# A change to a kernel

A Trainium2 kernel in raw Bass. Each change is traced through the code before it is run; then its result is given, and at the end why.

## The inputs

From the reference program:

~~~python
kernel_name = 'mk_sandwich_d1_jaxref_r4_8b3aa0'
~~~

The reference program's inputs, by name, type and shape:

~~~text
L0_attn_x: float32 [4, 1024, 256]
L0_attn_Wq: float32 [256, 256]
L0_attn_bq: float32 [256]
L0_attn_Wk: float32 [256, 256]
L0_attn_bk: float32 [256]
L0_attn_Wv: float32 [256, 256]
L0_attn_bv: float32 [256]
L0_attn_Wp: float32 [256, 256]
L0_attn_bp: float32 [256]
L0_ffn_w1_w: float32 [1024, 256]
L0_ffn_w1_s: float32 [1024]
L0_ffn_w2_w: float32 [1024, 256]
L0_ffn_w2_s: float32 [1024]
L0_ffn_h1_w: float32 [1024, 1024]
L0_ffn_h1_s: float32 [1024]
L0_ffn_h2_w: float32 [1024, 1024]
L0_ffn_h2_s: float32 [1024]
L0_ffn_w3_w: float32 [256, 1024]
L0_ffn_w3_s: float32 [256]
~~~

## The kernel

This version passes the check below. Parts that the changes do not touch are left out, as marked.

~~~python
from contextlib import ExitStack
from dataclasses import dataclass
import concourse.bass as bass
from concourse import mybir
F32 = mybir.dt.float32
F32R = mybir.dt.float32r
BF16 = mybir.dt.bfloat16
I32 = mybir.dt.int32
ACT = mybir.ActivationFunctionType
ALU = mybir.AluOpType
AX = mybir.AxisListType
P = 128
BATCH, SEQ, DIM = 4, 1024, 256
HEADS, HEAD_DIM = 16, 16
HIDDEN = 1024
TOKENS = BATCH * SEQ
BLK = 512
BLOCKS = TOKENS // BLK
TILES = BLK // P
CT = DIM // P
HT = HIDDEN // P
QUAD = 4
QUADS = BATCH * HEADS // QUAD
ST = SEQ // P
QROWS = QUAD * HEAD_DIM
STACK = 6 * HEAD_DIM
STACK_M = STACK + 3
EPS = 1e-5
SCALE = HEAD_DIM ** -0.5
HEADROOM, BOUND_LIMIT = 40, 60
NORMS_LIMIT = (BOUND_LIMIT / SCALE) ** 2
NORMS_MARGIN = 1.05
LOW_BITS = 0xFFF
Q_PART = [0, 0, 1, 1, 0, 2]
K_PART = [0, 1, 0, 1, 2, 0]
W1_AT, W2_AT = 0, CT * HIDDEN
H1_AT = 2 * CT * HIDDEN
H2_AT = H1_AT + HT * HIDDEN
W3_AT = H2_AT + HT * HIDDEN
W_ALL = W3_AT + HT * DIM
W_CHUNK = W_ALL // QUADS
S1_AT, S2_AT, SH1_AT, SH2_AT, S3_AT, S_ALL = 0, HT, 2 * HT, 3 * HT, 4 * HT, 4 * HT + CT
@dataclass
class Constants:
# ... lines 45 to 47 left out
    scales: object
    ident: object
    spread: object
    gather: object
# ... lines 52 to 57 stand in the diff
        dram[name] = nc.dram_tensor(name, shape, dt, kind="Internal").ap()
        return dram[name]
    q_scr = scratch("q_scr", (3, BATCH * DIM, SEQ), BF16)
    k_scr = scratch("k_scr", (3, BATCH * DIM, SEQ), BF16)
    v_scr = scratch("v_scr", (QUADS * P, ST, P), F32)
# ... lines 63 to 69 stand in the diff
            signs=sb("signs", [P, 4, CT, DIM], F32R),
# ... lines 71 to 73 left out
            ident=sb("ident", [P, P], F32),
            spread=sb("spread", [HEADS, CT, P], F32),
            gather=sb("gather", [P, 2 * CT, 2 * HEADS], BF16),
            eps=sb("eps", [P, 1], F32),
# ... lines 78 to 94 stand in the diff
    v_rows = v_scr.rearrange("(b q p) s n -> b q p s n", p=P, q=HEADS // QUAD)
    with ExitStack() as ctx:
        def sb(name, shape, dt):
            return ctx.enter_context(nc.sbuf_tensor(name, shape, dt))
        def sem(name):
            return ctx.enter_context(nc.semaphore(name))
        x_in = [sb(f"x_in{u}", [P, TILES, DIM], F32) for u in range(2)]
        x_norm = [sb(f"x_norm{u}", [P, TILES, DIM], F32) for u in range(2)]
        x_hi = [sb(f"x_hi{u}", [P, CT, BLK], F32R) for u in range(2)]
        x_lo = [sb(f"x_lo{u}", [P, CT, BLK], F32R) for u in range(2)]
        qkv = sb("qkv", [P, 3 * CT, BLK], F32)
# ... lines 106 to 111 stand in the diff
        v_aug = [sb(f"v_aug{u}", [P, TILES, HEADS, 2 * HEAD_DIM], F32) for u in range(2)]
        stats = sb("stats", [P, TILES, 6], F32)
        mean_var = sb("mean_var", [P, TILES, 2], F32)
        std = sb("std", [P, TILES], F32)
# ... lines 116 to 122 stand in the diff
        stats_seen = sem("stats_seen")
# ... lines 124 to 139 left out
        aug_set = sem("aug_set")
        square_done = sem("square_done")
        norms_done = sem("norms_done")
        norms_read = sem("norms_read")
# ... lines 144 to 147 left out
        summed = sem("summed")
# ... lines 149 to 166 stand in the diff
                sp.dma_start(x_in[u][:, :, :], x_blk[n]).then_inc(x_loaded[u], 16)
            def first(b, u, n):
                load(0, 0)
                sp.dma_start(w_tr[:, :, :, :], attn_wT).then_inc(tr_loaded, 16)
                sp.dma_start(w_nat[:, :, :], attn_w).then_inc(nat_loaded, 16)
                sp.dma_start(bias[:, :], attn_b).then_inc(small_loaded, 16)
                load(1, 1)
                sp.dma_start(const.scales[:, :], ffn_s).then_inc(small_loaded, 16)
            def body(b, last):
                for u in range(2):
# ... lines 177 to 187 left out
                    for q in range(HEADS // QUAD):
                        sp.dma_start(v_rows[b, q, :, TILES * u:TILES * (u + 1), :],
                                     v_aug[u][:, :, QUAD * q:QUAD * (q + 1), :]
                                     .rearrange("p t h n -> p t (h n)")).then_inc(stored[u], 16)
            first(0, 0, 0)
            with sp.Fori(0, BATCH - 1) as b:
                body(b, False)
# ... lines 195 to 200 stand in the diff
                dve.wait_ge(x_loaded[u], 16 * (b + 1))
# ... lines 202 to 204 left out
                dve.sem_inc(stats_seen, 1)
# ... lines 206 to 218 left out
            def parts(b, u, n):
                dve.wait_ge(qk_copied, QK * (n + 1))
                dve.wait_ge(stored[u], 16 * (STORES * b + 1))
# ... lines 222 to 224 left out
                dve.tensor_tensor(rest[:, :, :], qkv[:, 0:QK, :], part[0][u][:, :, :],
# ... lines 226 to 232 stand in the diff
            def first(b, u, n):
# ... lines 234 to 239 left out
                dve.tensor_scalar(alpha[:, :], abs_sum[:, :], 1.0 / DIM, None, ALU.mult).then_inc(alpha_done, 1)
                low_of_x(b, u, n)
# ... lines 242 to 267 stand in the diff
            pool.affine_select(out=gather[:, :, :], in_=gather[:, :, :], compare_op=ALU.is_ge, fill=0.0,
                               base=HEAD_DIM - 1, pattern=[[-P, QK], [HEAD_DIM, 2 * HEADS]],
                               channel_multiplier=-1).then_inc(filled, 1)
            pool.sem_inc(low_done, 1)
            pool.sem_inc(rest_done, 1)
            pool.sem_inc(vT_done, 1)
# ... lines 274 to 282 stand in the diff
                    pool.wait_ge(high_done, n + 1)
                    pool.wait_ge(norms_done, n + 1)
                    pool.tensor_tensor(square[:, :, :], part[0][u][:, :, :], part[0][u][:, :, :],
                                       ALU.mult).then_inc(square_done, 1)
                    pool.wait_ge(mid_done, n + 1)
                    pool.wait_ge(stored[u], 16 * (STORES * b + 1))
# ... lines 289 to 291 left out
        def _(act):
# ... lines 293 to 311 left out
            def first(b, u, n):
# ... lines 313 to 319 left out
                act.wait_ge(aug_set, 4)
            def body(now, ahead):
                if ahead:
                    std_of(*ahead)
                copy_qkv(*now)
                copy_v(*now)
# ... lines 326 to 336 stand in the diff
                                         x_norm[u][:, t, c * P:(c + 1) * P], ident[:, :])
                i.then_inc(xT_done, 1)
            def project_x(b, u, n):
# ... lines 340 to 347 stand in the diff
                        i = pe.matmul(qkv_ps[:, m, :], w, x_lo[u][:, c, :], start=False, stop=(c == CT - 1))
                    i.then_inc(qkv_done, 1)
# ... lines 350 to 357 left out
            def sum_squares(b, u, n):
                pe.wait_ge(square_done, n + 1)
                for m in range(QK):
# ... lines 361 to 602 stand in the diff
                            pe.wait_ge(probs_ready, g * N + ((2, 3, 1)[a] if a < 3 else a + 1))
                            for tb in range(2):
                                i = pe.matmul(s_ps[a % 3][:, tb * BLK:(tb + 1) * BLK],
# ... lines 606 to 625 stand in the diff
                            act.activation(probs[s % 2][j][:, :], s_ps[a % 3][:, :], ACT.Exp,
# ... lines 627 to 643 stand in the diff
    x_blk = x.rearrange("b (h t p) c -> (b h) p t c", p=P, t=TILES)
    o_blk = out.rearrange("b (h t p) c -> (b h) p t c", p=P, t=TILES)
    y_blk = y_scr.rearrange("(b c a d) t -> b c a d t", b=BATCH, c=CT, d=2 * HEAD_DIM)
    y_heads = y_scr.rearrange("(b h d) t -> b h d t", b=BATCH, d=2 * HEAD_DIM)
    with ExitStack() as ctx:
        def sb(name, shape, dt):
            return ctx.enter_context(nc.sbuf_tensor(name, shape, dt))
        def sem(name):
            return ctx.enter_context(nc.semaphore(name))
# ... lines 653 to 661 left out
        h_hi = [sb(f"h_hi{a}", [P, HT, BLK], F32R) for a in range(2)]
        h_lo = [sb(f"h_lo{a}", [P, HT, BLK], F32R) for a in range(2)]
# ... lines 664 to 669 left out
        std = sb("ln_std", [P, TILES], F32)
# ... lines 671 to 673 left out
        side = ctx.enter_context(nc.psum_tensor("side_ps", [P, CT, BLK], F32))
# ... lines 675 to 717 left out
        L2_AT, L3_AT, OUT_AT = 2 * HT, 3 * HT, 4 * HT
# ... lines 719 to 733 left out
        def ln_out(f):
            return 3 * f + 4 if not isinstance(f, int) or f < BLOCKS - 1 else 3 * f + 2
        block = ctx.enter_context(nc.Block())
# ... lines 737 to 772 left out
        def _(pe):
# ... lines 774 to 802 left out
            def turn_out(f):
                turn_back(oT, (oT_copied, CT * (f + 1)), oT_turned)
# ... lines 805 to 811 left out
            def wide(i, t0, w_at, width, ms, hi, lo, done_before):
                for k in range(HT):
                    if done_before is not None:
                        pe.wait_ge(h_lo_done, done_before + k + 1)
                    for m in ms:
                        if k == 0:
                            wait_bank(pe, i, t0 + m)
                        tile(i, t0 + m, w_at, width, m, [(k, k == HT - 1)], hi, lo)
# ... lines 820 to 824 left out
            def step(i, u, ahead, behind):
                pe.wait_ge(x2_lo_done, i + 1)
                for n in range(HT):
# ... lines 828 to 852 stand in the diff
            pe.wait_ge(bits_done, 1)
            pe.transpose(side[0:1, 0, 0:P], top_row_bits[:, :], ident[:, :]).then_inc(bits_turned, 1)
# ... lines 855 to 863 left out
        def _(act):
            def ln_std(n):
                act.wait_ge(ln_var_done, TILES * (n + 1))
                act.activation(std[:, :], mean_var[:, :, 1], ACT.Sqrt, bias=eps[:, :]).then_inc(ln_std_done, 1)
            def high_of_y(t):
                act.wait_ge(y_done, t + 1)
                act.wait_ge(proj_done, t)
                act.activation(y_hi[:, :, :], y[:, :, :], ACT.Copy).then_inc(y_hi_done, 1)
# ... lines 872 to 879 left out
            def high_of_x1(t):
                act.wait_ge(x2T_done, t + 1)
                act.activation(x2_hi[:, :, :], side[:, :, :], ACT.Copy).then_inc(x2_hi_done, 1)
# ... lines 883 to 899 left out
            def step(i, u, ahead, behind):
                t = i + 1
                for n in range(HT):
                    act.wait_ge(tile_done, NT * i + 2 * n + 1)
                    if n >= 3:
                        act.wait_ge(prod_done, HT * i + n - 2)
                    else:
                        act.wait_ge(prod_done, HT * i)
                    act.activation(gate[n % 3][:, :], bank_of(2 * n)[:, :], ACT.Silu,
# ... lines 909 to 930 stand in the diff
                    act.activation(oT[:, m, :], bank_of(OUT_AT + m)[:, :], ACT.Copy,
# ... lines 932 to 936 left out
        def _(dve):
# ... lines 938 to 951 left out
            def inverse_sums(t):
                dve.wait_ge(y_loaded, 16 * (CT + 1) * (t + 1))
                dve.wait_ge(spread_done, t)
                dve.reciprocal(rsum[:, :], sums[:, :]).then_inc(rsum_done, 1)
            def divide_y(t):
                dve.wait_ge(spread_done, t + 1)
                dve.tensor_tensor(y[:, :, :], side[:, :, :], y[:, :, :], ALU.mult).then_inc(y_done, 1)
                dve.wait_ge(y_hi_done, t + 1)
                dve.wait_ge(y_done, t + 1)
                dve.tensor_tensor(y_lo[:, :, :], y[:, :, :], y_hi[:, :, :].bitcast(F32),
                                  ALU.subtract).then_inc(y_lo_done, 1)
# ... lines 963 to 975 left out
            def low_of_x1(t):
                dve.wait_ge(x2_hi_done, t + 1)
                dve.tensor_tensor(x2_lo[:, :, :], side[:, :, :], x2_hi[:, :, :].bitcast(F32),
                                  ALU.subtract).then_inc(x2_lo_done, 1)
            def out_stats(f):
                dve.wait_ge(oT_turned, f + 1)
                ln_stats(ln_out(f), side_t)
            def out_sum(f, u):
                ln_norm(ln_out(f), o_sb, side_t, o_norm)
                dve.wait_ge(o_norm, TILES * (f + 1))
                dve.tensor_tensor(o_sb[:, :, :], o_sb[:, :, :], x1[u][:, :, :], ALU.add).then_inc(o_done, 1)
# ... lines 987 to 1003 left out
            def step(i, u, ahead, behind):
                t = i + 1
                for n in range(HT):
                    dve.wait_ge(gate_done, HT * i + n + 1)
                    dve.wait_ge(tile_done, NT * i + 2 * n + 2)
                    dve.wait_ge(h_lo_done, 3 * HT * i + n - 2 if n > 2 else 3 * HT * i)
                    dve.scalar_tensor_tensor(hid[n % 3][:, :], bank_of(2 * n + 1)[:, :],
                                             scales[:, S2_AT + n:S2_AT + n + 1], gate[n % 3][:, :],
# ... lines 1012 to 1034 stand in the diff
            dve.wait_ge(bits_turned, 1)
            dve.tensor_reduce(top_bits[:, :], side[0:1, 0, 0:P], AX.X, ALU.max).then_inc(bits_done, 1)
            dve.wait_ge(bits_done, 2)
            dve.tensor_scalar(any_low[:, :], top_bits[:, :], 0.0, None, ALU.is_gt).then_inc(bits_done, 1)
# ... lines 1039 to 1052 left out
    attn_b = [np.asarray(a) for a in (L0_attn_bq, L0_attn_bk, L0_attn_bv, L0_attn_bp)]
    ffn = [np.asarray(a) for a in (L0_ffn_w1_w, L0_ffn_w2_w, L0_ffn_h1_w, L0_ffn_h2_w, L0_ffn_w3_w)]
    ffn_s = [np.asarray(a) for a in (L0_ffn_w1_s, L0_ffn_w2_s, L0_ffn_h1_s, L0_ffn_h2_s, L0_ffn_w3_s)]
# ... lines 1056 to 1068 left out
    layer(nc, out=out, **ins)
    r = run_bass_kernel_spmd(nc, [arrays], core_ids=[0])
    return r.results[0]["out"]
~~~

## The check

Each version is built for the chip and then run in the instruction-level simulator with its race detector on. The run must end, and the outputs must be finite and agree with the reference within bounds. A version can fail by a data race, a semaphore race, a deadlock, NaN or inf, wrong values, a read of memory that it has not written, or a refusal by the build. The simulator fills memory that was never written with NaN and refuses most reads of bytes that still belong to an earlier tile.

## Change 1, to the kernel above

~~~diff
--- before.py
+++ after.py
@@ -52,6 +52,22 @@
     eps: object
     top_norms: object
     wide_range: object
+@dataclass
+class Quads:
+    q: object
+    k: object
+    v: object
+    loaded: object
+def load_stacks(sp, q_scr, k_scr, q, k, g, done):
+    for i in range(6):
+        at = slice(i * HEAD_DIM, (i + 1) * HEAD_DIM)
+        for st, scr, s in ((q, q_scr, Q_PART[i]), (k, k_scr, K_PART[i])):
+            sp.dma_start(st[at, :, :], scr[s, bass.ds(g * QROWS, QROWS), :]
+                         .rearrange("(j d) t -> d j t", d=HEAD_DIM)).then_inc(done, 16)
+def load_quad(sp, q_scr, k_scr, v_scr, quads, g, u):
+    load_stacks(sp, q_scr, k_scr, quads.q[u], quads.k[u], g, quads.loaded[u])
+    sp.dma_start(quads.v[u][:, :, :], v_scr[bass.ds(g * P, P), :, :]).then_inc(quads.loaded[u], 16)
+QUAD_LOADS = 6 * 2 + 1
 def layer(nc, x, attn_w, attn_wT, attn_b, ffn_w, ffn_s, out):
     dram = {}
     def scratch(name, shape, dt):
@@ -63,7 +79,9 @@
     m_scr = scratch("m_scr", (3, BATCH * HEADS, SEQ), BF16)
     y_scr = scratch("y_scr", (QUADS * P, SEQ), F32)
     w_scr = scratch("w_scr", (P, W_ALL), F32)
-    with ExitStack() as keep:
+    with ExitStack() as keep, ExitStack() as until_ffn:
+        def right(name, shape, dt):
+            return until_ffn.enter_context(nc.sbuf_tensor(name, shape, dt, side="right"))
         def sb(name, shape, dt):
             return keep.enter_context(nc.sbuf_tensor(name, shape, dt))
         c = Constants(
@@ -78,17 +96,23 @@
             top_norms=sb("top_norms", [2 * HEADS, BLOCKS], F32),
             wide_range=sb("wide_range", [1, 1], I32),
         )
-        project(nc, x, attn_w, attn_wT, attn_b, ffn_s, c, q_scr, k_scr, v_scr)
-        bound_scores(nc, c, m_scr)
-        row_maxima(nc, c, q_scr, k_scr, m_scr)
+        quads = Quads(
+            q=[right(f"q_st{u}", [STACK_M, QUAD, SEQ], BF16) for u in range(2)],
+            k=[right(f"k_st{u}", [STACK_M, QUAD, SEQ], BF16) for u in range(2)],
+            v=[right(f"v_st{u}", [P, ST, P], F32) for u in range(2)],
+            loaded=[keep.enter_context(nc.semaphore(f"quad_loaded{u}")) for u in range(2)],
+        )
+        project(nc, x, attn_w, attn_wT, attn_b, ffn_s, c, q_scr, k_scr, v_scr, m_scr, quads)
         W = sb("W", [P, W_ALL], F32R)
         w_bits = sb("w_bits", [P, QUADS], F32)
-        attention(nc, q_scr, k_scr, v_scr, m_scr, y_scr, ffn_w, w_scr, W, w_bits)
+        attention(nc, c, q_scr, k_scr, v_scr, m_scr, y_scr, ffn_w, w_scr, W, w_bits, quads)
+        until_ffn.close()
         tail_ffn(nc, x, y_scr, c, W, w_bits, out)
-def project(nc, x, attn_w, attn_wT, attn_b, ffn_s, const, q_scr, k_scr, v_scr):
+def project(nc, x, attn_w, attn_wT, attn_b, ffn_s, const, q_scr, k_scr, v_scr, m_scr, quads):
     signs, alpha, bias, ident, eps, gather = (const.signs, const.alpha, const.bias, const.ident, const.eps,
                                               const.gather)
     QK = 2 * CT
+    ROWS = BATCH * HEADS
     x_blk = x.rearrange("b (h t p) c -> (b h) p t c", p=P, t=TILES)
     q_rows = q_scr.rearrange("s (b c p) t -> s b p c t", p=P, c=CT)
     k_rows = k_scr.rearrange("s (b c p) t -> s b p c t", p=P, c=CT)
@@ -106,6 +130,13 @@
         rest = sb("rest", [P, QK, BLK], F32)
         part = [[sb(f"part{s}{u}", [P, QK, BLK], BF16) for u in range(2)] for s in range(3)]
         square = sb("square", [P, QK, BLK], BF16)
+        top = sb("top_of_blocks", [2 * HEADS, 1], F32)
+        top_qk = sb("top_qk", [1, 2], F32)
+        product = sb("product", [1, 1], F32)
+        bound = sb("bound", [1, 1], F32)
+        ones = sb("ones", [1, ROWS], F32)
+        zeros = sb("zeros", [ROWS, SEQ], BF16)
+        shift = sb("shift", [ROWS, SEQ], BF16)
         w_nat = sb("w_nat", [P, 4 * CT, DIM], F32)
         w_tr = sb("w_tr", [P, 4, CT, DIM], F32)
         abs_sum = sb("abs_sum", [P, 4 * CT], F32)
@@ -116,7 +147,9 @@
         rstd = sb("rstd", [P, TILES], F32)
         xT_ps = ctx.enter_context(nc.psum_tensor("xT_ps", [P, CT, BLK], F32))
         qkv_ps = ctx.enter_context(nc.psum_tensor("qkv_ps", [P, 3 * CT, BLK], F32))
-        norm_ps = qkv_ps[0:2 * HEADS, 2, :]
+        norm_ps = xT_ps[0:2 * HEADS, 0, :]
+        top_ps = xT_ps[0:1, 0, 0:2 * HEADS]
+        bound_ps = xT_ps[0:ROWS, 1, 0:1]
         vT_ps = qkv_ps[:, 0:2, :].rearrange("p a (t c) -> p (a t) c", c=DIM)
         x_loaded = [sem(f"x_loaded{u}") for u in range(2)]
         stats_done = sem("stats_done")
@@ -149,18 +182,26 @@
         alpha_done = sem("alpha_done")
         eps_set = sem("eps_set")
         filled = sem("filled")
+        ident_set = sem("ident_set")
+        bound_set = sem("bound_set")
+        top_done = sem("top_done")
+        top_turned = sem("top_turned")
+        product_done = sem("product_done")
+        root_done = sem("root_done")
+        bound_spread = sem("bound_spread")
+        shift_done = sem("shift_done")
+        shift_stored = sem("shift_stored")
         stored = [sem(f"stored{u}") for u in range(2)]
         STORES = 3 * 2 + HEADS // QUAD
         MT = 3 * CT
         block = ctx.enter_context(nc.Block())
         def blocks(eng, first, body):
             first(0, 0, 0)
+            body((0, 0, 0), (0, 1, 1))
             with eng.Fori(0, BATCH - 1) as b:
-                body((b, 0, 2 * b), (b, 1, 2 * b + 1))
                 body((b, 1, 2 * b + 1), (b + 1, 0, 2 * b + 2))
-            b = BATCH - 1
-            body((b, 0, 2 * b), (b, 1, 2 * b + 1))
-            body((b, 1, 2 * b + 1), None)
+                body((b + 1, 0, 2 * b + 2), (b + 1, 1, 2 * b + 3))
+            body((BATCH - 1, 1, BLOCKS - 1), None)
         @block.sync
         def _(sp):
             def load(n, u):
@@ -195,6 +236,12 @@
             body(BATCH - 1, True)
             for u in range(2):
                 sp.wait_ge(stored[u], 16 * (STORES * BATCH + 1))
+            for u in range(2):
+                load_quad(sp, q_scr, k_scr, v_scr, quads, u, u)
+            sp.wait_ge(shift_done, 1)
+            for s, src in enumerate((shift, zeros, zeros)):
+                sp.dma_start(m_scr[s], src[:, :]).then_inc(shift_stored, 16)
+            sp.wait_ge(shift_stored, 48)
         @block.vector
         def _(dve):
             def normalise(b, u, n):
@@ -226,7 +273,7 @@
                                   ALU.subtract).then_inc(rest_done, 1)
                 dve.wait_ge(rest_done, n + 2)
                 dve.tensor_copy(part[1][u][:, :, :], rest[:, :, :]).then_inc(mid_done, 1)
-            def top_norm(b, u, n):
+            def top_norm(n):
                 dve.wait_ge(norms_done, n + 2)
                 dve.tensor_reduce(const.top_norms[:, bass.ds(n, 1)], norm_ps, AX.X, ALU.max)\
                     .then_inc(norms_read, 1)
@@ -242,26 +289,46 @@
             def body(now, ahead):
                 if ahead:
                     normalise(*ahead)
+                n = now[2]
+                if not isinstance(n, int) or n:
+                    top_norm(n - 1)
                 parts(*now)
                 if ahead:
                     low_of_x(*ahead)
-                top_norm(*now)
             blocks(dve, first, body)
+            top_norm(BLOCKS - 1)
+            dve.wait_ge(norms_read, BLOCKS)
+            dve.tensor_reduce(top[:, :], const.top_norms[:, :], AX.X, ALU.max).then_inc(top_done, 1)
+            dve.wait_ge(top_turned, 1)
+            dve.tensor_reduce(top_qk[:, :], top_ps.rearrange("a (s h) -> a s h", s=2), AX.X,
+                              ALU.max).then_inc(top_done, 1)
+            dve.wait_ge(top_done, 2)
+            dve.tensor_scalar(product[:, :], top_qk[:, 0:1], top_qk[:, 1:2], NORMS_MARGIN, ALU.mult,
+                              ALU.mult).then_inc(product_done, 1)
+            dve.wait_ge(product_done, 1)
+            dve.tensor_scalar(const.wide_range[:, :], product[:, :], NORMS_LIMIT, None, ALU.is_gt)
+            dve.wait_ge(bound_spread, 1)
+            dve.tensor_scalar(shift[:, :], zeros[:, :], bound_ps, HEADROOM / SCALE, ALU.subtract,
+                              ALU.add).then_inc(shift_done, 1)
         @block.gpsimd
         def _(pool):
             pool.memset(ident[:, :], 0.0).then_inc(filled, 1)
+            pool.wait_ge(filled, 1)
+            pool.affine_select(out=ident[:, :], in_=ident[:, :], compare_op=ALU.not_equal, fill=1.0,
+                               base=0, pattern=[[-1, P]], channel_multiplier=1).then_inc(ident_set, 1)
+            for u in range(2):
+                pool.memset(v_aug[u][:, :, :, HEAD_DIM:HEAD_DIM + 1], 1.0).then_inc(aug_set, 1)
+                pool.memset(v_aug[u][:, :, :, HEAD_DIM + 1:], 0.0).then_inc(aug_set, 1)
+            pool.memset(gather[:, :, :], 1.0).then_inc(filled, 1)
             pool.memset(const.spread[:, :, :], 1.0).then_inc(filled, 1)
-            pool.memset(gather[:, :, :], 1.0).then_inc(filled, 1)
             pool.wait_ge(filled, 3)
-            pool.affine_select(out=ident[:, :], in_=ident[:, :], compare_op=ALU.not_equal, fill=1.0,
-                               base=0, pattern=[[-1, P]], channel_multiplier=1).then_inc(filled, 1)
             pool.affine_select(out=const.spread[:, :, :], in_=const.spread[:, :, :], compare_op=ALU.is_ge,
                                fill=0.0, base=0, pattern=[[P, CT], [1, P]],
                                channel_multiplier=-HEAD_DIM).then_inc(filled, 1)
             pool.affine_select(out=gather[:, :, :], in_=gather[:, :, :], compare_op=ALU.is_ge, fill=0.0,
                                base=0, pattern=[[P, QK], [-HEAD_DIM, 2 * HEADS]],
                                channel_multiplier=1).then_inc(filled, 1)
-            pool.wait_ge(filled, 6)
+            pool.wait_ge(filled, 5)
             pool.affine_select(out=const.spread[:, :, :], in_=const.spread[:, :, :], compare_op=ALU.is_ge,
                                fill=0.0, base=HEAD_DIM - 1, pattern=[[-P, CT], [-1, P]],
                                channel_multiplier=HEAD_DIM).then_inc(filled, 1)
@@ -274,9 +341,13 @@
             pool.sem_inc(norms_done, 1)
             for u in range(2):
                 pool.sem_inc(stored[u], 16)
+            pool.memset(ones[:, :], 1.0).then_inc(bound_set, 1)
+            pool.memset(zeros[:, :], 0.0).then_inc(bound_set, 1)
+            pool.wait_ge(filled, 7)
+            pool.wait_ge(bound_set, 2)
             for u in range(2):
-                pool.memset(v_aug[u][:, :, :, HEAD_DIM:HEAD_DIM + 1], 1.0).then_inc(aug_set, 1)
-                pool.memset(v_aug[u][:, :, :, HEAD_DIM + 1:], 0.0).then_inc(aug_set, 1)
+                pool.memset(quads.k[u][STACK:STACK_M, :, :], 1.0).then_inc(bound_set, 1)
+                pool.wait_ge(bound_set, 3 + u)
             with pool.Fori(0, BATCH) as b:
                 for u in range(2):
                     n = 2 * b + u
@@ -326,11 +397,15 @@
                 if ahead:
                     high_of_x(*ahead)
             blocks(act, first, body)
+            act.wait_ge(product_done, 1)
+            act.activation(bound[:, :], product[:, :], ACT.Sqrt).then_inc(root_done, 1)
         @block.tensor
         def _(pe):
             def turn_x(b, u, n):
                 pe.wait_ge(norm_done, TILES * (n + 1))
                 pe.wait_ge(lo_done, n)
+                if not isinstance(n, int) or n >= 2:
+                    pe.wait_ge(norms_read, n - 1)
                 for t in range(TILES):
                     for c in range(CT):
                         i = pe.transpose(xT_ps[:, c, t * P:(t + 1) * P],
@@ -340,8 +415,6 @@
                 pe.wait_ge(lo_done, n + 1)
                 pe.wait_ge(aug_done, n)
                 for m in range(MT):
-                    if m == 2:
-                        pe.wait_ge(norms_read, n)
                     for c in range(CT):
                         w = signs[:, m // CT, c, (m % CT) * P:(m % CT + 1) * P]
                         pe.matmul(qkv_ps[:, m, :], w, x_hi[u][:, c, :], start=(c == 0), stop=False)
@@ -361,242 +434,144 @@
                     i = pe.matmul(norm_ps, gather[:, m, :], square[:, m, :], start=(m == 0), stop=(m == QK - 1))
                 i.then_inc(norms_done, 1)
             def first(b, u, n):
-                pe.wait_ge(filled, 8)
+                pe.wait_ge(ident_set, 1)
                 turn_x(b, u, n)
                 pe.wait_ge(signs_done, 1)
                 project_x(b, u, n)
+                pe.wait_ge(filled, 7)
             def body(now, ahead):
                 if ahead:
                     turn_x(*ahead)
                 turn_v(*now)
+                if ahead:
+                    project_x(*ahead)
                 sum_squares(*now)
-                if ahead:
-                    project_x(*ahead)
             blocks(pe, first, body)
-def bound_scores(nc, const, m_scr):
-    ROWS = BATCH * HEADS
-    with (nc.sbuf_tensor("top_of_blocks", [2 * HEADS, 1], F32) as top,
-          nc.sbuf_tensor("top_qk", [1, 2], F32) as top_qk,
-          nc.sbuf_tensor("product", [1, 1], F32) as product,
-          nc.sbuf_tensor("bound", [1, 1], F32) as bound,
-          nc.sbuf_tensor("ones", [1, ROWS], F32) as ones,
-          nc.sbuf_tensor("zeros", [ROWS, SEQ], BF16) as zeros,
-          nc.sbuf_tensor("shift", [ROWS, SEQ], BF16) as shift,
-          nc.psum_tensor("top_ps", [1, 2 * HEADS], F32) as top_ps,
-          nc.psum_tensor("bound_ps", [ROWS, 1], F32) as bound_ps,
-          nc.semaphore("bd_set") as bd_set, nc.semaphore("bd_top") as bd_top,
-          nc.semaphore("bd_turned") as bd_turned, nc.semaphore("bd_product") as bd_product,
-          nc.semaphore("bd_root") as bd_root, nc.semaphore("bd_spread") as bd_spread,
-          nc.semaphore("bd_shift") as bd_shift, nc.semaphore("bd_stored") as bd_stored,
-          nc.Block() as block):
-        @block.gpsimd
-        def _(pool):
-            pool.memset(ones[:, :], 1.0).then_inc(bd_set, 1)
-            pool.memset(zeros[:, :], 0.0).then_inc(bd_set, 1)
-        @block.vector
-        def _(dve):
-            dve.tensor_reduce(top[:, :], const.top_norms[:, :], AX.X, ALU.max).then_inc(bd_top, 1)
-            dve.wait_ge(bd_turned, 1)
-            dve.tensor_reduce(top_qk[:, :], top_ps[:, :].rearrange("a (s h) -> a s h", s=2), AX.X,
-                              ALU.max).then_inc(bd_top, 1)
-            dve.wait_ge(bd_top, 2)
-            dve.tensor_scalar(product[:, :], top_qk[:, 0:1], top_qk[:, 1:2], NORMS_MARGIN, ALU.mult,
-                              ALU.mult).then_inc(bd_product, 1)
-            dve.wait_ge(bd_product, 1)
-            dve.tensor_scalar(const.wide_range[:, :], product[:, :], NORMS_LIMIT, None, ALU.is_gt)
-            dve.wait_ge(bd_spread, 1)
-            dve.wait_ge(bd_set, 2)
-            dve.tensor_scalar(shift[:, :], zeros[:, :], bound_ps[:, 0:1],
-                              HEADROOM / SCALE, ALU.subtract, ALU.add).then_inc(bd_shift, 1)
-        @block.scalar
-        def _(act):
-            act.wait_ge(bd_product, 1)
-            act.activation(bound[:, :], product[:, :], ACT.Sqrt).then_inc(bd_root, 1)
-        @block.tensor
-        def _(pe):
-            pe.wait_ge(bd_top, 1)
-            pe.transpose(top_ps[:, :], top[:, :], const.ident[0:2 * HEADS, 0:2 * HEADS]).then_inc(bd_turned, 1)
-            pe.wait_ge(bd_root, 1)
-            pe.wait_ge(bd_set, 2)
-            pe.matmul(bound_ps[:, :], ones[:, :], bound[:, :], start=True, stop=True).then_inc(bd_spread, 1)
-        @block.sync
-        def _(sp):
-            sp.wait_ge(bd_shift, 1)
-            for s, src in enumerate((shift, zeros, zeros)):
-                sp.dma_start(m_scr[s], src[:, :]).then_inc(bd_stored, 16)
-            sp.wait_ge(bd_stored, 48)
-def row_maxima(nc, const, q_scr, k_scr, m_scr):
-    rows = m_scr.rearrange("s h (i p) -> (h i) s p", p=P)
+            pe.wait_ge(top_done, 1)
+            pe.transpose(top_ps, top[:, :], ident[0:2 * HEADS, 0:2 * HEADS]).then_inc(top_turned, 1)
+            pe.wait_ge(root_done, 1)
+            pe.wait_ge(bound_set, 2)
+            pe.matmul(bound_ps, ones[:, :], bound[:, :], start=True, stop=True).then_inc(bound_spread, 1)
+def attention(nc, const, q_scr, k_scr, v_scr, m_scr, y_scr, ffn_w, w_scr, W, w_bits, quads):
+    m_rows = m_scr.rearrange("s h (i p) -> (h i) s p", p=P)
+    q_st, k_st, v_st, loaded = quads.q, quads.k, quads.v, quads.loaded
     with ExitStack() as ctx:
         def sb(name, shape, dt):
             return ctx.enter_context(nc.sbuf_tensor(name, shape, dt))
         def sem(name):
             return ctx.enter_context(nc.semaphore(name))
-        q_st = sb("q_st", [STACK, QUAD, SEQ], BF16)
-        k_st = sb("k_st", [STACK, QUAD, SEQ], BF16)
-        top = sb("top", [P, QUAD * ST], F32)
-        neg = sb("neg", [QUAD * ST, P], F32)
-        left = sb("left", [QUAD * ST, P], F32)
-        left2 = sb("left2", [QUAD * ST, P], F32)
-        m_part = sb("m_part", [QUAD * ST, 3, P], BF16)
-        s_ps = [ctx.enter_context(nc.psum_tensor(f"s_ps{i}", [P, SEQ], F32)) for i in range(3)]
-        t_ps = ctx.enter_context(nc.psum_tensor("t_ps", [QUAD * ST, P], F32))
-        loaded = sem("mx_loaded")
-        scored = sem("mx_scored")
-        reduced = sem("mx_reduced")
-        turned = sem("mx_turned")
-        stepped = sem("mx_stepped")
-        stored = sem("mx_stored")
-        block = ctx.enter_context(nc.Block())
         N = QUAD * ST
-        @block.sync
-        def _(sp):
-            wide = sp.value_load(const.wide_range[:, :], min_val=0, max_val=1)
-            with sp.If(wide):
-                with sp.Fori(0, QUADS) as g:
-                    sp.wait_ge(turned, g + 1)
-                    for i in range(6):
-                        at = slice(i * HEAD_DIM, (i + 1) * HEAD_DIM)
-                        for st, scr, s in ((q_st, q_scr, Q_PART[i]), (k_st, k_scr, K_PART[i])):
-                            sp.dma_start(st[at, :, :], scr[s, bass.ds(g * QROWS, QROWS), :]
-                                         .rearrange("(j d) t -> d j t", d=HEAD_DIM)).then_inc(loaded, 16)
-                    sp.wait_ge(stepped, 6 * (g + 1) + 1)
-                    sp.dma_start(rows[bass.ds(g * N, N), :, :], m_part[:, :, :]).then_inc(stored, 16)
-                sp.wait_ge(stored, 16 * (QUADS + 1))
-        @block.scalar
-        def _(act):
-            for s in (turned, stepped, reduced):
-                act.sem_inc(s, 1)
-            act.sem_inc(stored, 16)
-        @block.tensor
-        def _(pe):
-            wide = pe.value_load(const.wide_range[:, :], min_val=0, max_val=1)
-            with pe.If(wide):
-                with pe.Fori(0, QUADS) as g:
-                    pe.wait_ge(loaded, 16 * 12 * (g + 1))
-                    for a in range(N):
-                        j, t = divmod(a, ST)
-                        if a >= 3:
-                            pe.wait_ge(reduced, g * N + a - 1)
-                        else:
-                            pe.wait_ge(reduced, g * N + 1)
-                        for h in range(2):
-                            i = pe.matmul(s_ps[a % 3][:, h * BLK:(h + 1) * BLK], q_st[:, j, t * P:(t + 1) * P],
-                                          k_st[:, j, h * BLK:(h + 1) * BLK], start=True, stop=True)
-                        i.then_inc(scored, 1)
-                    pe.wait_ge(reduced, (g + 1) * N + 1)
-                    pe.wait_ge(stepped, 6 * g + 1)
-                    pe.transpose(t_ps[:, :], top[:, :], const.ident[:, :]).then_inc(turned, 1)
-        @block.vector
-        def _(dve):
-            wide = dve.value_load(const.wide_range[:, :], min_val=0, max_val=1)
-            with dve.If(wide):
-                with dve.Fori(0, QUADS) as g:
-                    dve.wait_ge(turned, g + 1)
-                    for a in range(N):
-                        dve.wait_ge(scored, g * N + a + 1)
-                        dve.tensor_reduce(top[:, a:a + 1], s_ps[a % 3][:, :], AX.X, ALU.max).then_inc(reduced, 1)
-                    dve.wait_ge(turned, g + 2)
-                    dve.wait_ge(stored, 16 * (g + 1))
-                    k = 6 * g + 1
-                    dve.tensor_scalar(neg[:, :], t_ps[:, :], -1.0, None, ALU.mult).then_inc(stepped, 1)
-                    dve.wait_ge(stepped, k + 1)
-                    dve.tensor_copy(m_part[:, 0, :], neg[:, :]).then_inc(stepped, 1)
-                    dve.wait_ge(stepped, k + 2)
-                    dve.tensor_tensor(left[:, :], neg[:, :], m_part[:, 0, :], ALU.subtract).then_inc(stepped, 1)
-                    dve.wait_ge(stepped, k + 3)
-                    dve.tensor_copy(m_part[:, 1, :], left[:, :]).then_inc(stepped, 1)
-                    dve.wait_ge(stepped, k + 4)
-                    dve.tensor_tensor(left2[:, :], left[:, :], m_part[:, 1, :], ALU.subtract).then_inc(stepped, 1)
-                    dve.wait_ge(stepped, k + 5)
-                    dve.tensor_copy(m_part[:, 2, :], left2[:, :]).then_inc(stepped, 1)
-def attention(nc, q_scr, k_scr, v_scr, m_scr, y_scr, ffn_w, w_scr, W, w_bits):
-    with ExitStack() as ctx:
-        def sb(name, shape, dt):
-            return ctx.enter_context(nc.sbuf_tensor(name, shape, dt))
-        def sem(name):
-            return ctx.enter_context(nc.semaphore(name))
-        q_st = [sb(f"q_st{u}", [STACK_M, QUAD, SEQ], BF16) for u in range(2)]
-        k_st = [sb(f"k_st{u}", [STACK_M, QUAD, SEQ], BF16) for u in range(2)]
-        v_st = [sb(f"v_st{u}", [P, ST, P], F32) for u in range(2)]
         probs = [[sb(f"probs{w}{j}", [P, SEQ], F32) for j in range(QUAD)] for w in range(2)]
         y_sb = [sb(f"y_sb{u}", [P, SEQ], F32) for u in range(2)]
-        s_ps = [ctx.enter_context(nc.psum_tensor(f"sc_ps{i}", [P, SEQ], F32)) for i in range(3)]
+        low_bits = sb("low_bits", [P, W_CHUNK], I32)
+        row_top = sb("row_top", [P, N], F32)
+        neg = [sb(f"neg{s}", [N, P], F32) for s in range(3)]
+        m_part = sb("m_part", [N, 3, P], BF16)
+        s_ps = [ctx.enter_context(nc.psum_tensor(f"s_ps{i}", [P, SEQ], F32)) for i in range(3)]
         y_ps = ctx.enter_context(nc.psum_tensor("y_ps", [P, SEQ], F32))
-        loaded = [sem(f"loaded{u}") for u in range(2)]
-        ones_set = sem("ones_set")
+        turned_ps = y_ps[0:N, 0:P]
+        m_loaded = [sem(f"m_loaded{u}") for u in range(2)]
         scored = sem("scored")
         probs_ready = sem("probs_ready")
         pv_done = sem("pv_done")
         y_copied = sem("y_copied")
         y_stored = [sem(f"y_stored{u}") for u in range(2)]
         w_in_scr = sem("w_in_scr")
-        low_bits = sb("low_bits", [P, W_CHUNK], I32)
-        low_bits_done = sem("low_bits_done")
         w_seen = sem("w_seen")
         w_loaded = sem("w_loaded")
-        LOADS = 6 * 2 + 1 + 1
-        N = QUAD * ST
+        low_bits_done = sem("low_bits_done")
+        mx_loaded = sem("mx_loaded")
+        mx_scored = sem("mx_scored")
+        mx_reduced = sem("mx_reduced")
+        mx_turned = sem("mx_turned")
+        mx_split = sem("mx_split")
+        mx_stored = sem("mx_stored")
         block = ctx.enter_context(nc.Block())
         @block.sync
         def _(sp):
-            def load(g, u):
-                for i in range(6):
-                    at = slice(i * HEAD_DIM, (i + 1) * HEAD_DIM)
-                    for st, scr, s in ((q_st, q_scr, Q_PART[i]), (k_st, k_scr, K_PART[i])):
-                        sp.dma_start(st[u][at, :, :], scr[s, bass.ds(g * QROWS, QROWS), :]
-                                     .rearrange("(j d) t -> d j t", d=HEAD_DIM)).then_inc(loaded[u], 16)
+            wide = sp.value_load(const.wide_range[:, :], min_val=0, max_val=1)
+            with sp.If(wide):
+                sp.wait_ge(loaded[0], 16 * QUAD_LOADS)
+                with sp.Fori(0, QUADS) as g:
+                    sp.wait_ge(mx_turned, g + 1)
+                    load_stacks(sp, q_scr, k_scr, q_st[0], k_st[0], g, mx_loaded)
+                    sp.wait_ge(mx_split, 6 * (g + 1) + 1)
+                    sp.dma_start(m_rows[bass.ds(g * N, N), :, :], m_part[:, :, :]).then_inc(mx_stored, 16)
+                sp.wait_ge(mx_stored, 16 * (QUADS + 1))
+                load_stacks(sp, q_scr, k_scr, q_st[0], k_st[0], 0, mx_loaded)
+            def load_shift(g, u):
                 sp.dma_start(q_st[u][STACK:STACK_M, :, :],
-                             m_scr[:, bass.ds(g * QUAD, QUAD), :]).then_inc(loaded[u], 16)
-                sp.dma_start(v_st[u][:, :, :], v_scr[bass.ds(g * P, P), :, :]).then_inc(loaded[u], 16)
+                             m_scr[:, bass.ds(g * QUAD, QUAD), :]).then_inc(m_loaded[u], 16)
+            def to_scratch(g):
+                sp.dma_start(w_scr[:, bass.ds(g * W_CHUNK, W_CHUNK)],
+                             ffn_w[:, bass.ds(g * W_CHUNK, W_CHUNK)]).then_inc(w_in_scr, 16)
             def body(h, last):
                 for u in range(2):
                     g = 2 * h + u
                     sp.wait_ge(y_copied, g + 2)
                     sp.dma_start(y_scr[bass.ds(g * P, P), :], y_sb[u][:, :]).then_inc(y_stored[u], 16)
                     if not last:
-                        load(g + 2, u)
-                    sp.wait_ge(w_in_scr, 16 * (g + 1))
-                    sp.sem_inc(w_seen, 1)
-                    sp.dma_start(W[:, bass.ds(g * W_CHUNK, W_CHUNK)].bitcast(F32),
-                                 w_scr[:, bass.ds(g * W_CHUNK, W_CHUNK)]).then_inc(w_loaded, 16)
+                        load_quad(sp, q_scr, k_scr, v_scr, quads, g + 2, u)
+                        load_shift(g + 2, u)
                     if not (last and u):
-                        to_scratch(g + 1)
-            def to_scratch(g):
-                sp.dma_start(w_scr[:, bass.ds(g * W_CHUNK, W_CHUNK)],
-                             ffn_w[:, bass.ds(g * W_CHUNK, W_CHUNK)]).then_inc(w_in_scr, 16)
-            load(0, 0)
-            load(1, 1)
+                        sp.wait_ge(w_in_scr, 16 * (g + 2))
+                        sp.sem_inc(w_seen, 1)
+                        sp.dma_start(W[:, bass.ds((g + 1) * W_CHUNK, W_CHUNK)].bitcast(F32),
+                                     w_scr[:, bass.ds((g + 1) * W_CHUNK, W_CHUNK)]).then_inc(w_loaded, 16)
+                        if not last:
+                            to_scratch(g + 2)
+            load_shift(0, 0)
+            load_shift(1, 1)
             to_scratch(0)
+            sp.wait_ge(w_in_scr, 16)
+            sp.dma_start(W[:, 0:W_CHUNK].bitcast(F32), w_scr[:, 0:W_CHUNK]).then_inc(w_loaded, 16)
+            to_scratch(1)
             with sp.Fori(0, QUADS // 2 - 1) as h:
                 body(h, False)
             body(QUADS // 2 - 1, True)
             for u in range(2):
                 sp.wait_ge(y_stored[u], 16 * (QUADS // 2 + 1))
-            sp.wait_ge(w_loaded, 16 * QUADS)
         @block.gpsimd
         def _(pool):
             pool.sem_inc(y_copied, 1)
+            pool.sem_inc(low_bits_done, 1)
+            for s in (mx_turned, mx_split, mx_reduced):
+                pool.sem_inc(s, 1)
+            pool.sem_inc(mx_stored, 16)
             for u in range(2):
                 pool.sem_inc(y_stored[u], 16)
-            for u in range(2):
-                pool.memset(k_st[u][STACK:STACK_M, :, :], 1.0).then_inc(ones_set, 1)
         @block.tensor
         def _(pe):
-            def pv(g, u, s):
+            wide = pe.value_load(const.wide_range[:, :], min_val=0, max_val=1)
+            with pe.If(wide):
+                with pe.Fori(0, QUADS) as g:
+                    pe.wait_ge(mx_loaded, 16 * 12 * (g + 1))
+                    for a in range(N):
+                        j, t = divmod(a, ST)
+                        pe.wait_ge(mx_reduced, g * N + max(a - 2, 0) + 1)
+                        for h in range(2):
+                            i = pe.matmul(s_ps[a % 3][:, h * BLK:(h + 1) * BLK],
+                                          q_st[0][0:STACK, j, t * P:(t + 1) * P],
+                                          k_st[0][0:STACK, j, h * BLK:(h + 1) * BLK], start=True, stop=True)
+                        i.then_inc(mx_scored, 1)
+                    pe.wait_ge(mx_reduced, (g + 1) * N + 1)
+                    pe.wait_ge(mx_split, 6 * g + 1)
+                    pe.transpose(turned_ps, row_top[:, :], const.ident[:, :]).then_inc(mx_turned, 1)
+                pe.wait_ge(mx_loaded, 16 * 12 * (QUADS + 1))
+                pe.wait_ge(mx_split, 6 * QUADS + 1)
+            def pv(g, u, s, tb):
                 pe.wait_ge(probs_ready, 3 + g * N + QUAD * (s + 1))
-                for tb in range(2):
-                    for j in range(QUAD):
-                        i = pe.matmul(y_ps[32 * j:32 * (j + 1), tb * BLK:(tb + 1) * BLK],
-                                      v_st[u][:, s, 32 * j:32 * (j + 1)],
-                                      probs[s % 2][j][:, tb * BLK:(tb + 1) * BLK],
-                                      start=(s == 0), stop=(s == ST - 1), tile_position=(0, 32 * j))
+                for j in range(QUAD):
+                    i = pe.matmul(y_ps[32 * j:32 * (j + 1), tb * BLK:(tb + 1) * BLK],
+                                  v_st[u][:, s, 32 * j:32 * (j + 1)],
+                                  probs[s % 2][j][:, tb * BLK:(tb + 1) * BLK],
+                                  start=(s == 0), stop=(s == ST - 1), tile_position=(0, 32 * j))
                 i.then_inc(pv_done, 1)
-            pe.wait_ge(ones_set, 2)
             with pe.Fori(0, QUADS // 2) as h:
                 for u in range(2):
                     g = 2 * h + u
-                    pe.wait_ge(loaded[u], 16 * LOADS * (h + 1))
+                    pe.wait_ge(loaded[u], 16 * QUAD_LOADS * (h + 1))
+                    pe.wait_ge(m_loaded[u], 16 * (h + 1))
                     for s in range(ST):
                         for j in range(QUAD):
                             a = s * QUAD + j
@@ -606,20 +581,21 @@
                                               k_st[u][:, j, s * P:(s + 1) * P],
                                               q_st[u][:, j, tb * BLK:(tb + 1) * BLK], start=True, stop=True)
                             i.then_inc(scored, 1)
-                        if s == 1:
-                            pe.wait_ge(y_copied, g + 1)
-                        if s >= 1:
-                            pv(g, u, s - 1)
-                    pv(g, u, ST - 1)
+                            if (s, j) == (1, 1):
+                                pe.wait_ge(y_copied, g + 1)
+                            if s and j % 2:
+                                pv(g, u, s - 1, j // 2)
+                    pv(g, u, ST - 1, 0)
+                    pv(g, u, ST - 1, 1)
         @block.scalar
         def _(act):
-            act.sem_inc(pv_done, 2)
+            act.sem_inc(pv_done, 4)
             act.sem_inc(probs_ready, 3)
             with act.Fori(0, QUADS // 2) as h:
                 for u in range(2):
                     g = 2 * h + u
                     for s in range(ST):
-                        act.wait_ge(pv_done, g * ST + s + 1)
+                        act.wait_ge(pv_done, 2 * (g * ST + s + 1))
                         for j in range(QUAD):
                             a = s * QUAD + j
                             act.wait_ge(scored, g * N + a + 1)
@@ -627,17 +603,37 @@
                                            scale=SCALE).then_inc(probs_ready, 1)
         @block.vector
         def _(dve):
+            wide = dve.value_load(const.wide_range[:, :], min_val=0, max_val=1)
+            with dve.If(wide):
+                with dve.Fori(0, QUADS) as g:
+                    dve.wait_ge(mx_turned, g + 1)
+                    for a in range(N):
+                        dve.wait_ge(mx_scored, g * N + a + 1)
+                        dve.tensor_reduce(row_top[:, a:a + 1], s_ps[a % 3][:, :], AX.X,
+                                          ALU.max).then_inc(mx_reduced, 1)
+                    dve.wait_ge(mx_turned, g + 2)
+                    dve.wait_ge(mx_stored, 16 * (g + 1))
+                    dve.tensor_scalar(neg[0][:, :], turned_ps, -1.0, None, ALU.mult).then_inc(mx_split, 1)
+                    for s in range(3):
+                        dve.wait_ge(mx_split, 6 * g + 2 * s + 2)
+                        dve.tensor_copy(m_part[:, s, :], neg[s][:, :]).then_inc(mx_split, 1)
+                        if s < 2:
+                            dve.wait_ge(mx_split, 6 * g + 2 * s + 3)
+                            dve.tensor_tensor(neg[s + 1][:, :], neg[s][:, :], m_part[:, s, :],
+                                              ALU.subtract).then_inc(mx_split, 1)
             with dve.Fori(0, QUADS // 2) as h:
                 for u in range(2):
                     g = 2 * h + u
-                    dve.wait_ge(pv_done, 2 + (g + 1) * ST)
+                    dve.wait_ge(pv_done, 4 + 2 * (g + 1) * ST)
                     dve.wait_ge(y_stored[u], 16 * (h + 1))
                     dve.tensor_copy(y_sb[u][:, :], y_ps[:, :]).then_inc(y_copied, 1)
+                    dve.wait_ge(low_bits_done, 2 * g + 1)
                     dve.wait_ge(w_loaded, 16 * (g + 1))
                     dve.tensor_scalar(low_bits[:, :], W[:, bass.ds(g * W_CHUNK, W_CHUNK)].bitcast(I32), LOW_BITS,
                                       None, ALU.bitwise_and).then_inc(low_bits_done, 1)
-                    dve.wait_ge(low_bits_done, g + 1)
-                    dve.tensor_reduce(w_bits[:, bass.ds(g, 1)], low_bits[:, :], AX.X, ALU.max)
+                    dve.wait_ge(low_bits_done, 2 * g + 2)
+                    dve.tensor_reduce(w_bits[:, bass.ds(g, 1)], low_bits[:, :], AX.X, ALU.max)\
+                        .then_inc(low_bits_done, 1)
 def tail_ffn(nc, x, y_scr, const, W, w_bits, out):
     signs, alpha, bias, scales, ident, spread, eps = (const.signs, const.alpha, const.bias, const.scales,
                                                       const.ident, const.spread, const.eps)
@@ -828,25 +824,25 @@
                     for a, w_at in ((0, W1_AT), (1, W2_AT)):
                         wait_bank(pe, i, 2 * n + a)
                         tile(i, 2 * n + a, w_at, HIDDEN, n, [(0, False), (1, True)], x2_hi, x2_lo)
-                    if n == 2 and behind:
-                        turn_out(i - 1)
                 t = i + 1
+                if behind:
+                    turn_out(i - 1)
+                wide(i, L2_AT, H1_AT, HIDDEN, (0, 1, 2), h_hi[0], h_lo[0], 3 * HT * i)
                 if ahead:
                     if behind:
                         pe.wait_ge(o_norm, TILES * i)
                     spread_sums(t)
-                wide(i, L2_AT, H1_AT, HIDDEN, (0, 1, 2), h_hi[0], h_lo[0], 3 * HT * i)
+                wide(i, L2_AT, H1_AT, HIDDEN, (3, 4, 5), h_hi[0], h_lo[0], None)
                 if ahead:
                     project_y(t)
-                wide(i, L2_AT, H1_AT, HIDDEN, (3, 4, 5), h_hi[0], h_lo[0], None)
+                wide(i, L2_AT, H1_AT, HIDDEN, (6, 7), h_hi[0], h_lo[0], None)
                 if ahead:
                     turn_z(t)
-                wide(i, L2_AT, H1_AT, HIDDEN, (6, 7), h_hi[0], h_lo[0], None)
                 wide(i, L3_AT, H2_AT, HIDDEN, (0, 1, 2), h_hi[1], h_lo[1], 3 * HT * i + HT)
                 wide(i, L3_AT, H2_AT, HIDDEN, (3, 4, 5), h_hi[1], h_lo[1], None)
+                wide(i, L3_AT, H2_AT, HIDDEN, (6, 7), h_hi[1], h_lo[1], None)
                 if ahead:
                     turn_x1(t)
-                wide(i, L3_AT, H2_AT, HIDDEN, (6, 7), h_hi[1], h_lo[1], None)
                 wide(i, OUT_AT, W3_AT, DIM, (0, 1), h_hi[0], h_lo[0], 3 * HT * i + 2 * HT)
             def end():
                 turn_out(BLOCKS - 1)
@@ -909,22 +905,22 @@
                                    scale=scales[:, S1_AT + n:S1_AT + n + 1]).then_inc(gate_done, 1)
                     if n:
                         high_of_hidden(i, n - 1)
-                    if n == 5 and behind:
-                        ln_std(ln_out(i - 1))
                 high_of_hidden(i, HT - 1)
-                if ahead:
-                    high_of_y(t)
+                if behind:
+                    ln_std(ln_out(i - 1))
                 for n in range(HT):
                     gelu(i, 0, n)
                     if n == 2 and ahead:
+                        high_of_y(t)
+                    if n == 5 and ahead:
                         copy_z(t)
                 if ahead:
                     ln_std(ln_z(t))
                     ln_std(ln_x1(t))
                 for n in range(HT):
                     gelu(i, 1, n)
-                    if n == 5 and ahead:
-                        high_of_x1(t)
+                if ahead:
+                    high_of_x1(t)
                 act.wait_ge(oT_turned, i)
                 for m in range(CT):
                     act.wait_ge(tile_done, NT * i + OUT_AT + m + 1)
@@ -1012,23 +1008,22 @@
                                              ALU.mult, ALU.mult).then_inc(prod_done, 1)
                     if n:
                         low_of_hidden(i, 0, n - 1)
-                    if n == 1 and ahead:
-                        inverse_sums(t)
-                    if n == 4 and behind:
-                        out_stats(i - 1)
-                    if n == 6 and behind:
-                        out_sum(i - 1, 1 - u)
                 low_of_hidden(i, 0, HT - 1)
-                if ahead:
-                    divide_y(t)
+                if behind:
+                    out_stats(i - 1)
+                    out_sum(i - 1, 1 - u)
+                if ahead:
+                    inverse_sums(t)
                 for layer in (1, 2):
                     for n in range(HT):
                         high_of_hidden(i, layer, n)
                         if n:
                             low_of_hidden(i, layer, n - 1)
-                        if n == 6 and layer == 2 and ahead:
-                            low_of_x1(t)
+                        if n == 3 and layer == 1 and ahead:
+                            divide_y(t)
                     low_of_hidden(i, layer, HT - 1)
+                    if layer == 2 and ahead:
+                        low_of_x1(t)
                     if layer == 1 and ahead:
                         residual(t, *ahead)
             dve.tensor_reduce(top_row_bits[:, :], w_bits[:, :], AX.X, ALU.max).then_inc(bits_done, 1)
~~~

### Trace

1. Hunks in order.
- Helpers `Quads`, `load_stacks`, `load_quad` and `QUAD_LOADS` = 13 are new. The q/k/v stacks move to right-side SBUF.
- `bound_scores` folds into `project`; `row_maxima` folds into `attention`.
- `norm_ps`, `top_ps` and `bound_ps` now lie in `xT_ps`. `blocks` is peeled differently, `top_norm` runs one block late, and `project_x` precedes `sum_squares`.
- The pool setup order and the `filled` counts change, and the bound's semaphores are new.
- In attention, `m_loaded` is split off, the W chunk loads are issued one quad earlier, `pv` is split by `tb`, and `low_bits_done` counts by two.
- In the tail, the PE, ACT and DVE positions of turn_out, spread_sums, project_y, high_of_y, divide_y, copy_z and low_of_x1 move.

2. Does everything fit? The right side takes 16384 + 16384 + 8192 = 40960 B. In attention, W is 22528 * 4 = 90112, probs 32768, y_sb 8192, low_bits 5632, the small tiles about 2500 and the constants about 10300. The sum is near 190500 of about 212800 B. Project is near 170000 B from its printed tiles. PSUM is 2 + 6 banks in project and 6 + 2 in attention. Both fit.

3. Can `norm_ps` in bank 0 of `xT_ps` clash with the turns of x? `sum_squares(n)` follows `project_x(n+1)`, which waits `lo_done` n+2, so both readers of x(n+1) are past. `turn_x(n+2)` waits `norms_read` n+1, which `top_norm(n)` raises. For n=0, turn_x(2) waits 1. For the last turn, turn_x(7) waits 6. Closed by `pe.wait_ge(norms_read, n - 1)`.

4. Does the late `top_norm` close a cycle? DVE body(n) waits `norms_done` n+1, raised by sum_squares(n-1). That needs low_of_x(n) and square(n-1), both fed by DVE body(n-1). The peel runs 0, then (1,2), (3,4), (5,6), then 7. No cycle appears.

5. Setup counts. `filled` reaches 1 after the ident memset, 3 after gather and spread, 5 and then 7 after the selects. PE waits `ident_set` before its first transpose and `filled` 7 before gather is read. `zeros` is ready by `bound_set` 2, through PE's wait and then `bound_spread`. The k-stack ones occupy partitions 96 to 98, and the DMAs fill 0 to 95. Disjoint.

6. Attention, the split `pv`. The initial `pv_done` is 4. ACT at s=2, g=0 waits 6, which is both halves of pv(0), issued at j=1 and j=3 of s=1. The score at a=11 waits probs_ready 12, meaning exp a=8, which needs pv_done 6, already issued. DVE waits 4 + 16 = 20 at g=0. Bank ownership of `y_ps` is held by `y_copied` g+1 at (1,1). Consistent.

7. Wide branch. `mx_split` gets 1 + 2 + 2 + 1 = 6 per trip from 1; waits 6g+2, 6g+3, 6g+4, 6g+5 and 6g+6 all match. The final reload brings `mx_loaded` to 16*12*17, and PE waits exactly that. Closed.

8. W chunks. SP issues load g+1 in body g after `y_copied` g+2. DVE raises that count before it waits `w_loaded` 16*(g+1). Is load g known complete when load g+1 is issued? No printed wait names it: SP never waits on `w_loaded`. The Trainium skill's DMA page warns that two DMAs in flight on one semaphore can satisfy the first one's count with parts of the second. In the earlier order, load g+1 needed the `y_copied` of trip g+1, after the wait for g. A semaphore race is still unlikely here: the `w_in_scr` wait just before load g+1 counts `to_scratch(g+1)`, which SP queues behind load g, and the value is right.

9. `low_bits_done`: starts at 1, waits 2g+1 and 2g+2, two increments per trip. At g=15 it waits 31 and 32. Correct.

10. Tail, PE, block i with ahead: turn_out(i-1), L2 tiles 0 to 2, spread_sums(t), L2 tiles 3 to 5, project_y(t), L2 tiles 6 and 7, turn_z. The side banks go from out, through `o_norm`, to spread. DVE runs out_stats, out_sum and inverse_sums before layer 1. ACT runs ln_std(out) before its first gelu. That portion advances.

11. Do ACT and DVE agree on the y division? ACT runs gelu(i,0,0), (0,1), (0,2), then `if n == 2 and ahead: high_of_y(t)`, which begins `act.wait_ge(y_done, t + 1)`. The only printed increment of `y_done` is in `divide_y(t)` on DVE. DVE reaches it at `if n == 3 and layer == 1 and ahead`, after `high_of_hidden(i, 1, 3)`. That call splits hidden tile 3 of the layer that gelu(i,0,3) produces. ACT issues gelu(i,0,3) only after high_of_y(t).

12. Follow with numbers, i=0, t=1. ACT has done gelu n=0,1,2 and stands at y_done >= 2. DVE has split n=0,1,2 and stands in high_of_hidden(0,1,3), needing gelu n=3. y_done is 1, from t=0. PE has computed L2 tiles 3 to 5 and stands at project_y(1), which needs y_hi and y_lo. Nobody can raise y_done. The bodies of gelu and DVE high_of_hidden are left out, but the split must read gelu's result of the same n, so the dependence follows from the data. Before the change divide_y preceded layer 1 and high_of_y preceded all the gelus, so there was no such cycle.

13. Remaining moves. ACT high_of_x1 comes after all of gelu(1,·), and PE turn_x1 after L3 tiles 6 and 7; DVE low_of_x1 comes after the last low of layer 2. Those tiles need only gelu results, so this part has no cycle. copy_z at n=5 needs project_y, which is itself behind the stuck division.

14. Weighing. The `w_loaded` question in step 8 comes earlier in time, but a fault there would need two chunk loads overlapping, against the `w_in_scr` wait. The ACT/DVE cycle of steps 11 and 12 holds on every schedule with a block ahead. The forecast is a hang in the tail, with the semaphore race as the rival report.

Verdict before the run: it deadlocks (chance of passing: 12 in 100).

### Result

The version deadlocked.

~~~text
DeadlockException: Deadlock detected!
simulate(): machine quiescent with 8 timeline(s) still parked — deadlock:
  Core 0: ACT waits for DVE, DVE waits for ACT.
  The program has branches, so an instruction said to be still to come may never run.
  Core 0: ACT is stuck at I-6767 (EventSemaphore, just before kernel.py:867): y_done (Sem170) is 1 and must be >= 2. DVE I-7516 (TensorTensor, kernel.py:954) would add 1, but comes 2 instructions after I-7512, where DVE is stuck; 2 more instructions would add to it.
  Core 0: DVE is stuck at I-7512 (TensorCopy, kernel.py:999): gelu_done (Sem191) is 3 and must be >= 4. ACT I-6771 (Activation, kernel.py:894) would add 1, but comes 3 instructions after I-6767, where ACT is stuck; 60 more instructions would add to it.
  Core 0: PE is stuck at I-4874 (EventSemaphore, just before kernel.py:782): y_hi_done (Sem171) is 1 and must be >= 2. ACT I-6768 (Activation, kernel.py:867) would add 1, but comes 1 instruction after I-6767, where ACT is stuck; 2 more instructions would add to it.
  Core 0: SP is stuck at I-8467 (FusedRegOps, just before kernel.py:746): zT_done (Sem175) is 1 and must be >= 2. PE I-4925 (Matmult, kernel.py:789) would add 1, but comes 48 instructions after I-4874, where PE is stuck; 2 more instructions would add to it.
  Core 0: PL is stuck at I-8369 (EventSemaphore): barrier_Pool_Activation_PE_DVE_SP_gather (Sem96) is 0 and must be >= 4. SP I-8366 (Drain, just after kernel.py:755) would add 1, but comes 27 inst
~~~

## Trying a fix

Steps 11 and 12 found it: ACT lacks `y_done` 2, DVE lacks `gelu_done` 4. `divide_y` must precede the fourth gelu wait, so `n == 2`; PE and SP only follow. As a precaution on step 8's `w_loaded`, SP also waits for load g before load g+1.

~~~diff
--- before.py
+++ after.py
@@ -516,4 +516,5 @@
                     if not (last and u):
                         sp.wait_ge(w_in_scr, 16 * (g + 2))
+                        sp.wait_ge(w_loaded, 16 * (g + 1))
                         sp.sem_inc(w_seen, 1)
                         sp.dma_start(W[:, bass.ds((g + 1) * W_CHUNK, W_CHUNK)].bitcast(F32),
@@ -1020,5 +1021,5 @@
                         if n:
                             low_of_hidden(i, layer, n - 1)
-                        if n == 3 and layer == 1 and ahead:
+                        if n == 2 and layer == 1 and ahead:
                             divide_y(t)
                     low_of_hidden(i, layer, HT - 1)
~~~

After the third gelu `gelu_done` is 3, enough for DVE to reach `divide_y`. PE's `spread_sums` needs only layer 0, so `y_done` rises, ACT makes `y_hi`, and both engines go on. The new SP wait names a load already issued, so it adds no cycle, and it orders every later `w_loaded` increment after the counted ones. Left-out waits around `copy_z` and `residual`, or a race not yet reported, remain the risk; a pass is more likely. Chance of passing: 77 in 100.

The patched version passed the check.

The run confirms that the patched version ends and agrees with the reference; it was not run on a chip. `n == 2` cures the deadlock and keeps the division inside layer 1. The `w_loaded` wait adds no order here: the `w_in_scr` wait just before it already covers load g, through the `to_scratch(g+1)` queued behind it. "`spread_sums` needs only layer 0" is too narrow: `inverse_sums` also waits for `y_loaded`, and its link to the left-out body is a guess.

## Why change 1 failed

Two in-order engines advance only if neither side of a handshake first needs work that the other issues after its own wait. The code shows this, and the Trainium skill's PSUM page adds that ScalarE and VectorE queues are strict FIFO, so a chip would hang too (not run). Before the change, `high_of_y(t)` preceded every gelu and `divide_y(t)` preceded layer 1.

For `w_loaded` the rule is that an uncounted increment must be ordered after the wait or after the increments that the wait counted. Earlier, the `y_copied` wait of the next trip gave that order; after the change the `w_in_scr` wait before load g+1 gives it.

The trace in hindsight. Steps 11 and 12 decided it.

Step 12's "DVE has split n=0,1,2" is false: the high parts of 0 to 2 are issued, but the low parts only of 0 and 1, since `low_of_hidden(i, layer, n - 1)` follows the high call. Step 13's "need only gelu results" is false: the first L3 `wide` also waits on `h_lo_done`, fed by DVE's splits.

Steps 11 to 13 inferred bodies left out; the message settles DVE's wait on `gelu_done` and PE's wait on `y_hi_done`, and the other inferences stay unprinted.

Step 8's `w_loaded` loads do not overlap by the code: `to_scratch(g+1)` is queued behind load g on the same 16 engines, and SP waits for it on `w_in_scr` before load g+1; the failing run reported no race there. The patched version orders the loads by a wait on `w_loaded` too.

To carry over. When a cross-engine handshake is moved on in-order engines, compare the point, and in a loop the trip, at which each side reaches it: the producer must not first need, directly or through another engine, an item that the consumer issues only after its wait.
